# A change to a kernel

A Trainium2 kernel in raw Bass. Each change is traced through the code before it is run; then its result is given, and at the end why.

## The inputs

From the reference program:

~~~python
kernel_name = 'mk_prb_d1_jaxref_r8_9037d1'
_drawn_inputs = setup_inputs
def setup_inputs(seed: int=0):
    np.random.seed(seed)
    _w = jnp.asarray
    def _L0_attn_setup():
        import jax, jax.numpy as jnp
        import numpy as np
        EMBED_DIM = 128
        NUM_HEADS = 16
        HEAD_DIM = EMBED_DIM // NUM_HEADS
        BATCH = 2
        SEQ = 256
        NEG_INF = float('-inf')
        key = jax.random.key(seed)
        k1, k2, k3, k4, k5 = jax.random.split(key, 5)
        return {'query': jax.random.normal(k1, (BATCH, SEQ, EMBED_DIM), dtype=jnp.float32), 'key': jax.random.normal(k2, (BATCH, SEQ, EMBED_DIM), dtype=jnp.float32), 'value': jax.random.normal(k3, (BATCH, SEQ, EMBED_DIM), dtype=jnp.float32), 'in_proj_weight': jax.random.normal(k4, (3 * EMBED_DIM, EMBED_DIM), dtype=jnp.float32) * (1.0 / np.sqrt(EMBED_DIM)), 'out_proj_weight': jax.random.normal(k5, (EMBED_DIM, EMBED_DIM), dtype=jnp.float32) * (1.0 / np.sqrt(EMBED_DIM))}
    _L0_attn_in = _L0_attn_setup()
    def _L0_ffn_setup():
        import jax, jax.numpy as jnp
        import numpy as np
        H, I, E_ROUTED, TOP_K = (128, 352, 7, 2)
        B, S = (4, 256)
        def _expert(h, g, u, d):
            return jnp.einsum('...i,hi->...h', jax.nn.silu(h @ g.T) * (h @ u.T), d)
        key = jax.random.key(seed)
        ks = jax.random.split(key, 10)
        sc = 0.02
        return {'x': jax.random.normal(ks[0], (B, S, H), dtype=jnp.float32), 'sg': jax.random.normal(ks[1], (I, H), dtype=jnp.float32) * sc, 'su': jax.random.normal(ks[2], (I, H), dtype=jnp.float32) * sc, 'sd': jax.random.normal(ks[3], (H, I), dtype=jnp.float32) * sc, 'rg': jax.random.normal(ks[4], (E_ROUTED, I, H), dtype=jnp.float32) * sc, 'ru': jax.random.normal(ks[5], (E_ROUTED, I, H), dtype=jnp.float32) * sc, 'rd': jax.random.normal(ks[6], (E_ROUTED, H, I), dtype=jnp.float32) * sc, 'wr': jax.random.normal(ks[7], (E_ROUTED, H), dtype=jnp.float32) * sc, 'rb': jnp.zeros((E_ROUTED,), dtype=jnp.float32)}
    _L0_ffn_in = _L0_ffn_setup()
    _d = {'L0_attn_query': _L0_attn_in['query'], 'L0_attn_key': _L0_attn_in['key'], 'L0_attn_value': _L0_attn_in['value'], 'L0_attn_in_proj_weight': _L0_attn_in['in_proj_weight'], 'L0_attn_out_proj_weight': _L0_attn_in['out_proj_weight'], 'L0_ffn_sg': _L0_ffn_in['sg'], 'L0_ffn_su': _L0_ffn_in['su'], 'L0_ffn_sd': _L0_ffn_in['sd'], 'L0_ffn_rg': _L0_ffn_in['rg'], 'L0_ffn_ru': _L0_ffn_in['ru'], 'L0_ffn_rd': _L0_ffn_in['rd'], 'L0_ffn_wr': _L0_ffn_in['wr'], 'L0_ffn_rb': _L0_ffn_in['rb']}
    _x0 = _d['L0_attn_query']
    _d['L0_attn_query'] = jax.random.normal(jax.random.fold_in(jax.random.key(seed), 1), (16, 256, 128), dtype=_x0.dtype)
    del _x0
    return _d
def setup_inputs(seed=0):
    import zlib
    import numpy as np
    out = dict(_drawn_inputs(seed))
    spreads = {'L0_ffn_rb': (0.0, 0.8)}
    factors = {'L0_ffn_sg': 5.812,
     'L0_ffn_su': 5.644,
     'L0_ffn_sd': 5.678,
     'L0_ffn_rg': 8.0,
     'L0_ffn_ru': 8.0,
     'L0_ffn_rd': 8.0,
     'L0_ffn_wr': 8.0}
    for name, (base, spread) in spreads.items():
        noise = np.random.default_rng([zlib.crc32(name.encode()), seed]).standard_normal(out[name].shape)
        drawn = base * np.exp(spread * noise) if base else spread * noise
        out[name] = jnp.asarray(drawn.astype(out[name].dtype))
    for name, factor in factors.items():
        out[name] = (out[name] * factor).astype(out[name].dtype)
    return out
~~~

## The kernel

This version passes the check below. Parts that the changes do not touch are left out, as marked.

~~~python
import itertools
from contextlib import ExitStack
import numpy as np
import concourse.bass as bass
from concourse import mybir
F32 = mybir.dt.float32
F32R = mybir.dt.float32r
BF16 = mybir.dt.bfloat16
I32 = mybir.dt.int32
U32 = mybir.dt.uint32
ALU = mybir.AluOpType
ACT = mybir.ActivationFunctionType
AX = mybir.AxisListType
NB, SEQ, EMB = 16, 256, 128
HEADS, HD = 16, 8
QUADS = 4
NQ = NB * QUADS
TILES = NB * SEQ // 128
EXPERTS, INNER = 8, 352
ROUTED, TOPK = EXPERTS - 1, 2
TS = 512
NR = (TOPK * NB * SEQ + ROUTED * (TS - 1)) // TS
NSH = NB * SEQ // TS
NT = NR + NSH
SUB = TS // 128
MS = [128, 128, 96]
MT = len(MS)
W_U, W_D, WC = INNER, 2 * INNER, 2 * INNER + MT * 128
PIECE = EXPERTS * WC // NB
TPX = EXPERTS * INNER // 128
WT = 3 * 128
N_MS = 6
N_PREP = 8
LAG = 2
ROW = EMB + 1
NXG, NYS = 7, 4
R_MAX = 96
NEG = -1e30
SCALE = float(HD) ** -0.5
EPS = 1e-5
C_ID, C_MASK, C_LT, C_COL, C_THR, C_IDX, C_TRI = 0, 128, 256, 384, 388, 396, 396 + NR
C_ROW = C_TRI + ROUTED * ROUTED + 1
C_ALL = C_ROW + TILES
S_IN, S_V, S_R, S_OUT, S_ALL = 0, 256, 384, 392, 520
def constants():
    c = np.zeros((128, C_ALL), np.float32)
    p = np.arange(128)
    c[:, C_ID:C_ID + 128] = np.eye(128)
    c[:, C_MASK:C_MASK + 128] = np.where(p[:, None] >= p[None, :], 0.0, NEG)
    c[:, C_LT:C_LT + 128] = p[:, None] < p[None, :]
    for h in range(4):
        c[:R_MAX, C_COL + h] = p[:R_MAX] % 32 // HD == h
# ... lines 53 to 56 left out
    t = np.arange(TILES)
    c[:, C_ROW:C_ROW + TILES] = t // SUB * TS + SUB * p[:, None] + t % SUB
    return c
def piece_loads(b):
# ... lines 61 to 82 left out
LOADED = list(itertools.accumulate(16 * len(piece_loads(b)) for b in range(NB)))
def build(nc, x_d, small_d, rb_d, w_d, const_d, out_d):
    with ExitStack() as ctx:
        def sb(name, shape, dt=F32):
            return ctx.enter_context(nc.sbuf_tensor("sb_" + name, shape, dt))
        def sem(name):
            return ctx.enter_context(nc.semaphore(name))
        x_sb = sb("x_sb", [128, TILES, 128])
        xn_all = sb("xn_all", [128, TILES, ROW])
# ... lines 92 to 95 left out
        const = sb("const", [128, C_ALL])
# ... lines 97 to 103 left out
        wd = nc.dram_tensor("wd", (EXPERTS * 128, 2 * WC), F32).ap()
        xs_d = nc.dram_tensor("xs", (NR * TS, ROW), F32).ap()
        ys_d = nc.dram_tensor("ys", (TOPK * NB * SEQ, EMB), F32).ap()
        qk_d = nc.dram_tensor("qk", (NB * 3 * 128, 512), F32).ap()
        work = sb("work", [128, 4096])
        ring = sb("ring", [128, 3072], F32R)
        P = [work[:, 1536 * k:1536 * k + 1536] for k in range(2)]
# ... lines 111 to 133 left out
        warm = sb("warm", [128, 3])
        stage = sb("stage", [128, PIECE])
        w_hi = sb("w_hi", [128, PIECE], F32R)
        w_lo = sb("w_lo", [128, PIECE], F32R)
        rt_buf = sb("rt_buf", [128, 7, 8 * TILES])
        r_a, r_b, r_c, m_0, m_2, m_1, cum = [rt_buf[:, k, :].rearrange("p (e t) -> p e t", t=TILES) for k in range(7)]
        r_s = sb("r_s", [128, 6, TILES])
        selb = sb("selb", [128, ROUTED * TILES], BF16)
        r_e = sb("r_e", [128, 4, 8])
        wt = sb("wt", [128, TOPK, TILES])
        posu = sb("posu", [128, TOPK, TILES], U32)
        etab = sb("etab", [128, NR], I32)
        wb = [sb(f"wb{k}", [128, 2 * WC], F32R) for k in range(3)]
        xn_flat = xn_all[:, :, :].rearrange("p t e -> p (t e)")
        xg = [xn_flat[:, SUB * ROW * k:SUB * ROW * (k + 1)].rearrange("p (j e) -> p j e", j=SUB) for k in range(NXG)]
        s_b = [work[:, 512 * k:512 * k + 512] for k in range(2)]
        hf = [work[:, 1024 + 512 * k:1536 + 512 * k] for k in range(2)]
        ysb = [work[:, 2048 + 512 * k:2560 + 512 * k] for k in range(2)]
        v_flat = v_all[:, :, :].rearrange("p t e -> p (t e)")
        yst = [v_flat[:, 512 * k:512 * k + 512] for k in range(NYS)]
        hh = [ring[:, 512 * k:512 * k + 512] for k in range(2)]
        hl = [ring[:, 1024 + 512 * k:1536 + 512 * k] for k in range(2)]
        half = [[kz[k][:, 2 * a:2 * a + 2, :].rearrange("p a b -> p (a b)") for a in range(2)] for k in range(4)]
        xth, xtl = [half[k][0] for k in range(2)], [half[k][1] for k in range(2)]
        oh, ol = [half[2 + k][0] for k in range(2)], [half[2 + k][1] for k in range(2)]
        yg = [[v_all[:, 16 + 8 * a + SUB * k:16 + 8 * a + SUB * k + SUB, :] for k in range(TOPK)] for a in range(2)]
        ids = xn_all[:, :, EMB].bitcast(U32)
        ps = ctx.enter_context(nc.psum_tensor("ps", [128, 8, 512], F32))
        S0, J, X = ps[:, 0, :], ps[:, 6, :], ps[:, 7, :]
        S1 = ps[:, 1:3, :]
        T0 = ps[:, 3:5, :].rearrange("p b c -> p (b c)")
        T1 = ps[:, 5, :]
        TX = [ps[:, k, 0:256] for k in range(3)]
        VB = [ps[:, 3 + k, 0:272] for k in range(3)]
        G, U, Y = [ps[:, k, :] for k in (0, 1)], [ps[:, k, :] for k in (2, 3)], [ps[:, k, :] for k in (4, 5)]
        XT, YT = ps[:, 6, :], ps[:, 7, :]
        s_in = [sem(f"s_in{k}") for k in range(4)]
        s_sml = sem("s_sml")
        s_cst = sem("s_cst")
        s_zero = sem("s_zero")
        s_prep = sem("s_prep")
        s_std = sem("s_std")
        s_ms = sem("s_ms")
        names = ("proj qh ql kza kzd S1 S0 maxa maxb mhi mx Mt q4b ST0 ST1 ea eb sel PV OT T rc nm "
                 "xn xT xh xl V va lg tT oT wcp wsp wld rs idb var0 var rt rx selb id0 id1 cnts cnt pos tabs "
                 "G U s mul hh hl dn Yc YT yo xgT xth xtl oh ol res ob out")
        s = {n: sem("s_" + n) for n in names.split()}
        s_qk = [sem(f"s_qk{k}") for k in range(4)]
        s_qd = sem("s_qd")
        s_wd = sem("s_wd")
        s_disp = sem("s_disp")
        s_wb = [sem(f"s_wb{k}") for k in range(3)]
        s_xg = [sem(f"s_xg{k}") for k in range(NXG)]
        s_ys = [sem(f"s_ys{k}") for k in range(NYS)]
        s_yg = [sem(f"s_yg{k}") for k in range(2)]
        x_v = x_d.rearrange("b (s p) e -> p (b s) e", p=128)
        w_v = w_d.rearrange("p (t m c) -> p t m c", t=TPX, m=3)
        out_v = out_d.rearrange("b (s p) e -> p (b s) e", p=128)
        N_COUNT = 11
        N_SEND = 24
        STEPS = range(-8, NQ + 3)
        def quad(n):
            return n // 4, n % 4
        def isq(n):
            return 0 <= n < NQ
        def isb(b):
            return 0 <= b < NB
        def build_kz(eng, n, heads, event):
            _, j = quad(n)
# ... lines 203 to 216 left out
        def _(sp):
            for k in range(4):
                sp.dma_start(x_sb[:, 8 * k:8 * k + 8, :], x_v[:, 8 * k:8 * k + 8, :]).then_inc(s_in[k], 16)
                if k == 0:
                    sp.dma_start(small[:, :], small_d).then_inc(s_sml, 16)
                    sp.dma_start(const[:, :], const_d).then_inc(s_cst, 16)
                    sp.dma_start(rb[:, :], rb_d.partition_broadcast(128)).then_inc(s_cst, 16)
            sp.wait_ge(s_ms, N_MS)
            sp.dma_start(xs_d.rearrange("(p r) e -> p (r e)", p=128).rearrange("p (a c) -> p a c", c=SUB * ROW),
                         w_hi[:, 0:SUB * ROW].bitcast(F32).unsqueeze(1).to_broadcast([128, NR, SUB * ROW])).then_inc(s_zero, 16)
            def store_piece(b):
                e, part = b // 2, b % 2
                sp.wait_ge(s["wsp"], b + 1)
                for k, src in enumerate((w_hi, w_lo)):
                    c0 = WC * k + PIECE * part
                    sp.dma_start(wd[128 * e:128 * e + 128, c0:c0 + PIECE], src[:, :].bitcast(F32)).then_inc(s_wd, 16)
            for n in STEPS:
# ... lines 234 to 247 left out
                if j == 3 and isb(b + 2):
                    sp.wait_ge(s["ql"], b + 3)
                    for r, q, k in ((0, qk_h, qk_h), (1, qk_l, qk_h), (2, qk_h, qk_l)):
                        row = (b + 2) * 384 + 128 * r
                        for a, z, src in ((0, 512, q),) if q is k else ((0, 256, q), (256, 512, k)):
                            sp.dma_start(qk_d[row:row + 128, a:z], src[:, a:z].bitcast(F32)).then_inc(s_qd, 16)
                if j == 0 and isb(b + 1):
                    store_piece(b + 1)
# ... lines 256 to 259 left out
            def load_weights(i):
                if i > NR:
                    return
                if i >= 3:
                    sp.wait_ge(s["dn"], MT * (i - 2))
                if i < NR:
                    e = sp.value_load(etab[0:1, i:i + 1], min_val=0, max_val=ROUTED - 1)
                    rows = wd[bass.ds(e * 128, 128), :]
                else:
                    rows = wd[ROUTED * 128:EXPERTS * 128, :]
                sp.dma_start(wb[i % 3][:, :].bitcast(F32), rows).then_inc(s_wb[i % 3], 16)
            def load_tokens(i):
                if i >= NR:
                    return
                if i >= NXG:
                    k = i - NXG
                    sp.wait_ge(s_ys[k % NYS], SUB * 16 * (k // NYS + 1))
                sp.dma_start(xg[i % NXG], xs_d[TS * i:TS * i + TS, :].rearrange("(p j) e -> p j e", j=SUB))\
                    .then_inc(s_xg[i % NXG], 16)
            def load_results(c):
                if c >= NSH:
                    return
                if c >= 2:
                    sp.wait_ge(s["ob"], c - 1)
                for k in range(TOPK):
                    row = k * NB * SEQ + TS * c
                    sp.dma_start(yg[c % 2][k], ys_d[row:row + TS, :].rearrange("(p j) e -> p j e", j=SUB))\
                        .then_inc(s_yg[c % 2], 16)
            sp.wait_ge(s["tabs"], 1)
            sp.wait_ge(s_wd, NB * 32)
            load_weights(0)
            sp.wait_ge(s_disp, TOPK * TILES * 16)
            sp.wait_ge(s["lg"], NB)
            for i in range(3):
                load_tokens(i)
            for i in range(1, 3):
                load_weights(i)
            for i in range(NR):
                load_tokens(i + 3)
                load_weights(i + 3)
            for k in range(NYS):
                sp.wait_ge(s_ys[k], SUB * 16 * len(range(k, NR, NYS)))
            for c in range(2):
                load_results(c)
            for c in range(NSH):
                sp.wait_ge(s["ob"], c + 1)
                sp.dma_start(out_v[:, SUB * c:SUB * c + SUB, :], x_sb[:, SUB * c:SUB * c + SUB, :]).then_inc(s["out"], 16)
                load_results(c + 2)
            sp.wait_ge(s["out"], NSH * 16)
        @block.gpsimd
        def _(pool):
            pool.memset(w_hi[:, :].bitcast(F32), 1.0).then_inc(s_ms, 1)
            for buf in mexp:
                pool.memset(buf[:, :, :].bitcast(F32), 0.0).then_inc(s_ms, 1)
            pool.memset(ones_b[:, :], 1.0).then_inc(s_ms, 1)
            pool.memset(v_sb[:, :, :, :], 0.0).then_inc(s_ms, 1)
            pool.wait_ge(s_ms, N_MS - 1)
            pool.memset(v_sb[:, :, :, HD:HD + 1], 1.0).then_inc(s_ms, 1)
            for f in range(NB):
                if f % 4 == 0:
                    pool.wait_ge(s["rs"], f // 4 + 1)
                for t in (2 * f, 2 * f + 1):
                    last = pool.tensor_scalar(xn_all[:, t, 0:EMB], x_sb[:, t, :], mv[:, t, 0:1], rstd[:, t:t + 1],
                                              ALU.subtract, ALU.mult)
                last.then_inc(s["xn"], 1)
            def send(k, t):
                pool.indirect_dma_start(out=xs_d, out_offset=bass.IndirectOffsetOnAxis(ap=posu[:, k, t:t + 1], axis=0),
                                        in_=xn_all[:, t, :], in_offset=None).then_inc(s_disp, 16)
            for n in STEPS:
                b, j = quad(n)
                if j == 0 and isb(b):
                    if b == 0:
                        pool.wait_ge(s["lg"], NB)
                        pool.wait_ge(s_ms, N_MS)
                    if isq(n - 1):
# ... lines 335 to 362 left out
                if N_SEND <= n < N_SEND + TILES:
                    k, t = divmod(2 * (n - N_SEND), TILES)
                    if n == N_SEND:
                        pool.wait_ge(s["id0"], 1)
                        pool.wait_ge(s["pos"], 1)
                        pool.wait_ge(s_zero, 16)
                    if k == 1 and t == 0:
                        pool.wait_ge(s["id1"], 1)
                    send(k, t)
                    send(k, t + 1)
            def attention_low(c):
                pool.wait_ge(s["oh"], c + 1)
                if c >= 2:
                    pool.wait_ge(s["dn"], MT * (NR + c - 2) + 1)
                pool.tensor_tensor(ol[c % 2], o_all[:, c * TS:(c + 1) * TS], oh[c % 2].bitcast(F32),
                                   ALU.subtract).then_inc(s["ol"], 1)
            for i in range(NR):
                if i >= NR - 2:
                    attention_low(i - NR + 2)
                pool.wait_ge(s["yo"], i + 1)
                for j in range(SUB):
                    row = xg[i % NXG][:, j, EMB:ROW].bitcast(U32)
                    pool.indirect_dma_start(out=ys_d, out_offset=bass.IndirectOffsetOnAxis(ap=row, axis=0),
                                            in_=yst[i % NYS][:, EMB * j:EMB * j + EMB], in_offset=None,
                                            bounds_check=TOPK * NB * SEQ - 1, oob_is_err=False)\
                        .then_inc(s_ys[i % NYS], 16)
            for c in range(2, NSH):
                attention_low(c)
        @block.scalar
        def _(act):
            def load_table(k, function):
                act.activation(warm[:, k:k + 1], eps[:, :], function)
            act.wait_ge(s["var0"], 1)
            load_table(0, ACT.Sqrt)
            def deviations(k):
                act.wait_ge(s["var"], 2 * k + 2)
                act.activation(std[:, 8 * k:8 * k + 8], mv[:, 8 * k:8 * k + 8, 1], ACT.Sqrt, bias=eps[:, 0:1])\
                    .then_inc(s_std, 1)
            def values(f):
                act.wait_ge(s["V"], f + 1)
                both = VB[f % 3].rearrange("p (t c) -> p t c", t=2)
                act.activation(v_all[:, 2 * f:2 * f + 2, :], both[:, :, 0:128], ACT.Copy)
                act.activation(logit[:, :, 2 * f:2 * f + 2], both[:, :, 128:136].rearrange("p t e -> p e t"),
                               ACT.Copy).then_inc(s["lg"], 1)
            for k in range(4):
                deviations(k)
            load_table(1, ACT.Exp)
            for f in range(NB):
                act.wait_ge(s["xT"], f + 1)
                act.activation(xh_all[:, f * SEQ:(f + 1) * SEQ], TX[f % 3], ACT.Copy).then_inc(s["xh"], 1)
                if f:
                    values(f - 1)
            values(NB - 1)
            for n in STEPS:
# ... lines 417 to 433 left out
                if j == 1 and isb(b - 1):
                    act.wait_ge(s["tT"], b)
                    act.activation(o_all[:, (b - 1) * SEQ:b * SEQ], T1[:, 0:256], ACT.Copy).then_inc(s["oT"], 1)
                if isq(n - 1):
                    act.wait_ge(s["PV"], n)
# ... lines 439 to 446 left out
            def gate(u):
                m = MS[u % MT]
                act.wait_ge(s["G"], u + 1)
                if u >= 2:
                    act.wait_ge(s["mul"], u - 1)
                act.activation(s_b[u % 2][0:m, :], G[u % 2][0:m, :], ACT.Silu).then_inc(s["s"], 1)
            def high(u):
                m = MS[u % MT]
                act.wait_ge(s["mul"], u + 1)
                if u >= 2:
                    act.wait_ge(s["dn"], u - 1)
                act.activation(hh[u % 2][0:m, :], hf[u % 2][0:m, :], ACT.Copy).then_inc(s["hh"], 1)
            def tokens_high(i):
                if i >= NR:
                    return
                act.wait_ge(s["xgT"], i + 1)
                if i >= 2:
                    act.wait_ge(s["dn"], MT * (i - 1))
                act.activation(xth[i % 2], XT, ACT.Copy).then_inc(s["xth"], 1)
            def result(i):
                act.wait_ge(s["dn"], MT * (i + 1))
                if i >= 2:
                    act.wait_ge(s["YT"], i - 1)
                act.activation(ysb[i % 2], Y[i % 2], ACT.Copy).then_inc(s["Yc"], 1)
            act.wait_ge(s["PV"], NQ)
            tokens_high(0)
            for u in range(NT * MT + 3):
                i, m = u // MT, u % MT
                if u < NT * MT:
                    gate(u)
                if 1 <= u <= NT * MT:
                    high(u - 1)
                if m == 1 and i + 1 < NT:
                    tokens_high(i + 1)
                if m == 0 and NR <= i < NT:
                    c = i - NR
                    if c >= 2:
                        act.wait_ge(s["dn"], MT * (i - 1))
                    act.activation(oh[c % 2], o_all[:, c * TS:(c + 1) * TS], ACT.Copy).then_inc(s["oh"], 1)
                if m == 2 and i >= 1:
                    result(i - 1)
        @block.tensor
        def _(pe):
            def mm3(out, wh, wl, xh_, xl_, start, stop):
                pe.matmul(out, wh, xh_, start=start, stop=False, skip_group_check=True)
                pe.matmul(out, wh, xl_, start=False, stop=False, skip_group_check=True)
                return pe.matmul(out, wl, xh_, start=False, stop=stop, skip_group_check=True)
            pe.wait_ge(s_prep, N_PREP)
            pe.wait_ge(s["idb"], 1)
            pe.wait_ge(s_ms, N_MS)
            def values(f):
                pe.wait_ge(s["xl"], f + 1)
                if f >= 3:
                    pe.wait_ge(s["lg"], f - 2)
                for t in range(2):
                    cols = slice(f * SEQ + 128 * t, f * SEQ + 128 * t + 128)
                    for k, (lh, w) in enumerate(((xh_all, small_h), (xl_all, small_h), (xh_all, small_l))):
                        last = pe.matmul(VB[f % 3][:, 136 * t:136 * t + 136], lh[:, cols], w[:, S_V:S_R + 8],
                                         start=(t == 0 and k == 0), stop=(k == 2), skip_group_check=True)
                last.then_inc(s["V"], 1)
            for f in range(NB):
                pe.wait_ge(s["xn"], f + 1)
                if f >= 3:
# ... lines 510 to 515 left out
            values(NB - 1)
            pe.wait_ge(s["lg"], NB)
            pe.wait_ge(s["xl"], NB)
            for n in STEPS:
                b, j = quad(n)
# ... lines 521 to 616 left out
            pe.wait_ge(s["nm"], NQ)
            pe.wait_ge(s["oT"], NB)
            def weights(i):
                k = min(i, NR) % 3
                return wb[k][:, 0:WC], wb[k][:, WC:2 * WC]
            def tokens(i):
                if i < NR:
                    return xth[i % 2], xtl[i % 2]
                c = i - NR
                return xh_all[:, c * TS:(c + 1) * TS], xl_all[:, c * TS:(c + 1) * TS]
            def gate_up(u):
# ... lines 628 to 630 left out
                if m == 0 and i < NR:
                    pe.wait_ge(s["xth"], i + 1)
                    pe.wait_ge(s["xtl"], i + 1)
                if u >= 2:
                    pe.wait_ge(s["mul"], u - 1)
                wh, wl = weights(i)
                for o, w0, ev in ((U, W_U, "U"), (G, 0, "G")):
                    cols = slice(w0 + 128 * m, w0 + 128 * m + MS[m])
                    mm3(o[u % 2][0:MS[m], :], wh[:, cols], wl[:, cols], *tokens(i), True, True).then_inc(s[ev], 1)
            def down(u):
                i, m = u // MT, u % MT
                y = Y[i % 2]
                if m == 0 and i >= 2:
                    pe.wait_ge(s["Yc"], i - 1)
                if m == 0 and i >= NR:
                    pe.wait_ge(s["oh"], i - NR + 1)
                    pe.wait_ge(s["ol"], i - NR + 1)
                    mm3(y, small_h[:, S_OUT:S_OUT + 128], small_l[:, S_OUT:S_OUT + 128],
                        oh[(i - NR) % 2], ol[(i - NR) % 2], True, False)
                pe.wait_ge(s["hh"], u + 1)
                pe.wait_ge(s["hl"], u + 1)
                wh, wl = weights(i)
                rows, cols = slice(0, MS[m]), slice(W_D + 128 * m, W_D + 128 * m + 128)
                last = mm3(y, wh[rows, cols], wl[rows, cols], hh[u % 2][rows, :], hl[u % 2][rows, :],
                           m == 0 and i < NR, m == MT - 1)
                last.then_inc(s["dn"], 1)
            def tokens_in(i):
                if i >= NR:
                    return
                pe.wait_ge(s_xg[i % NXG], 16 * (i // NXG + 1))
                if i:
                    pe.wait_ge(s["xtl"], i)
                for k in range(SUB):
                    last = pe.transpose(XT[:, 128 * k:128 * k + 128], xg[i % NXG][:, k, 0:EMB], ident)
                last.then_inc(s["xgT"], 1)
            def result_out(i):
                pe.wait_ge(s["Yc"], i + 1)
                if i:
                    pe.wait_ge(s["yo"], i)
                for k in range(SUB):
                    last = pe.transpose(YT[:, 128 * k:128 * k + 128], ysb[i % 2][:, 128 * k:128 * k + 128], ident)
                last.then_inc(s["YT"], 1)
            tokens_in(0)
            for u in range(NT * MT + 4):
                i, m = u // MT, u % MT
                if u < NT * MT:
                    gate_up(u)
                if m == 1 and i + 1 < NT:
                    tokens_in(i + 1)
                if 2 <= u < NT * MT + 2:
                    down(u - 2)
                if m == 0 and i >= 2:
                    result_out(i - 2)
        @block.vector
        def _(dve):
            chain = [0]
            def link(ins, wait=True):
                chain[0] += 1
                ins.then_inc(s_prep, 1)
                if wait:
                    dve.wait_ge(s_prep, chain[0])
# ... lines 692 to 695 left out
            for k in range(4):
# ... lines 697 to 704 left out
                if k == 0:
# ... lines 706 to 709 left out
                    link(dve.tensor_copy(ident_r[:, :], ident), wait=False)
                    link(dve.tensor_copy(mask_b[:, :], const[:, C_MASK:C_MASK + 128]), wait=False)
                    link(dve.tensor_copy(lt_b[:, :], const[:, C_LT:C_LT + 128]), wait=False)
                    link(dve.tensor_copy(ident_b[:, :], ident), wait=False)
                    assert chain[0] == N_PREP
# ... lines 715 to 723 left out
            def routing():
                n = ROUTED
                cnt = 0
                def rt(ins):
                    nonlocal cnt
                    cnt += 1
                    ins.then_inc(s["rt"], 1)
                    dve.wait_ge(s["rt"], cnt)
                def over(ap):
                    return ap.unsqueeze(1).to_broadcast([128, n, TILES])
                def summed(out, ap):
                    rt(dve.tensor_reduce(out, ap[:, 0:n, :].rearrange("p e t -> p t e"), AX.X, ALU.add))
                a, b, c = r_a[:, 0:n, :], r_b[:, 0:n, :], r_c[:, 0:n, :]
                dve.tensor_copy(ids, const[:, C_ROW:C_ROW + TILES]).then_inc(s["id0"], 1)
                dve.wait_ge(s["lg"], NB)
                rt(dve.tensor_tensor(a, logit[:, 0:n, :], rb[:, 0:n].unsqueeze(2).to_broadcast([128, n, TILES]), ALU.add))
                rt(dve.tensor_reduce(r_s[:, 0, :], a.rearrange("p e t -> p t e"), AX.X, ALU.max))
# ... lines 741 to 746 left out
                rt(ins)
                summed(r_s[:, 1, :], r_a)
                rt(dve.reciprocal(r_s[:, 2, :], r_s[:, 1, :]))
                rt(dve.tensor_tensor(a, a, over(r_s[:, 2, :]), ALU.mult))
                yield
                for d in range(1, n):
                    rt(dve.tensor_tensor(r_c[:, 0:n - d, :], r_a[:, 0:n - d, :], r_a[:, d:n, :], ALU.is_ge))
                    rt(dve.tensor_tensor(r_b[:, d:n, :], r_b[:, d:n, :], r_c[:, 0:n - d, :], ALU.add))
                    rt(dve.tensor_tensor(r_b[:, 0:n - d, :], r_b[:, 0:n - d, :], r_c[:, 0:n - d, :], ALU.subtract))
                    if d % 2 == 0:
                        yield
                rt(dve.tensor_scalar(m_0[:, 0:n, :], b, 0.5, None, ALU.is_lt))
                rt(dve.tensor_scalar(m_2[:, 0:n, :], b, 1.5, None, ALU.is_lt))
                dve.tensor_copy(selb[:, :], rt_buf[:, 4, 0:n * TILES]).then_inc(s["selb"], 1)
                yield
                rt(dve.tensor_tensor(c, a, m_2[:, 0:n, :], ALU.mult))
                summed(r_s[:, 3, :], r_c)
                rt(dve.reciprocal(r_s[:, 4, :], r_s[:, 3, :]))
                rt(dve.tensor_tensor(m_1[:, 0:n, :], m_2[:, 0:n, :], m_0[:, 0:n, :], ALU.subtract))
                yield
                for k, m in enumerate((m_0, m_1)):
                    rt(dve.tensor_tensor(c, a, m[:, 0:n, :], ALU.mult))
                    summed(r_s[:, 5, :], r_c)
                    rt(dve.tensor_tensor(wt[:, k, :], r_s[:, 5, :], r_s[:, 4, :], ALU.mult))
                yield
                yield
                yield
                yield
                dve.wait_ge(s["cnts"], 1)
                f = n * TILES
                rt(dve.tensor_copy(rt_buf[:, 0, 0:f], J[:, 0:f]))
                dve.tensor_copy(rt_buf[:, 1, 0:f], J[:, f:2 * f]).then_inc(s["cnt"], 1)
                dve.wait_ge(s["cnt"], 1)
                yield
                src = r_b
                for step, dst in ((1, cum), (2, m_2), (4, cum), (8, m_2), (16, cum)):
                    rt(dve.tensor_tensor(dst[:, 0:n, step:], src[:, 0:n, step:], src[:, 0:n, 0:TILES - step], ALU.add))
                    rt(dve.tensor_copy(dst[:, 0:n, 0:step], src[:, 0:n, 0:step]))
                    src = dst
# ... lines 786 to 789 left out
                rt(dve.tensor_tensor(b, cum[:, 0:n, :], b, ALU.subtract))
                rt(dve.tensor_tensor(a, a, b, ALU.add))
                rt(dve.tensor_copy(total, cum[:, 0:n, TILES - 1]))
                over8 = rt_buf[:, 2, 0:8 * n].rearrange("p (e k) -> p e k", k=8)
# ... lines 794 to 808 left out
                rt(dve.tensor_reduce(rt_buf[:, 4, 0:NR], past, AX.X, ALU.add))
                dve.tensor_scalar(etab[:, :], rt_buf[:, 4, 0:NR], float(n - 1), None, ALU.min).then_inc(s["tabs"], 1)
                yield
                for k, m in enumerate((m_0, m_1)):
                    rt(dve.tensor_tensor(c, a, m[:, 0:n, :], ALU.mult))
                    summed(r_s[:, k, :], r_c)
                dve.tensor_copy(posu[:, :, :], r_s[:, 0:2, :]).then_inc(s["pos"], 1)
                yield
            route = routing()
            for n in STEPS:
                b, j = quad(n)
                if isq(n + 1):
# ... lines 821 to 823 left out
                    dve.tensor_reduce(negm[:, 1, :], S1.rearrange("p g (h k) -> p (g h) k", h=2), AX.X,
                                      ALU.max, negate=True).then_inc(s["maxa"], 1)
                    dve.wait_ge(s["S0"], n + 2)
                    dve.tensor_reduce(negm[:, 0, :], S0.rearrange("p (h k) -> p h k", h=4), AX.X,
                                      ALU.max, negate=True).then_inc(s["maxb"], 1)
                    slots = mexp[(j + 1) % 2][:, :, R_MAX:R_MAX + 8].rearrange("p t (h c) -> p t h c", c=2)
                    dve.wait_ge(s["maxa"], n + 2)
# ... lines 831 to 841 left out
                if isq(n - 2):
# ... lines 843 to 848 left out
                    dve.wait_ge(s["rc"], n - 1)
                    if j == 2 and isb(b - 1):
                        dve.wait_ge(s["tT"], b)
                    dve.tensor_tensor(on[:, :, 32 * j9:32 * j9 + 32].rearrange("p t (h d) -> p t h d", h=4),
                                      view[:, :, :, 0:HD], rden[:, :, :].unsqueeze(3).to_broadcast([128, 2, 4, HD]),
                                      ALU.mult).then_inc(s["nm"], 1)
                if isq(n + 1):
                    dve.wait_ge(s["Mt"], n + 2)
                    if isq(n - 1):
                        dve.wait_ge(s["ST1"], n)
                    dve.tensor_tensor(q4b[(j + 1) % 2], S0[:, 0:256], q4[(j + 1) % 4].bitcast(F32), ALU.add)\
                        .then_inc(s["q4b"], 1)
                if isq(n):
                    next(route, None)
                if n == N_SEND + TILES // 2 - 1:
                    dve.wait_ge(s_disp, TILES * 16)
                    dve.tensor_scalar(ids, const[:, C_ROW:C_ROW + TILES], float(NB * SEQ), None, ALU.add)\
                        .then_inc(s["id1"], 1)
            def tokens_low(i):
                if i >= NR:
                    return
                dve.wait_ge(s["xth"], i + 1)
                dve.tensor_tensor(xtl[i % 2], XT, xth[i % 2].bitcast(F32), ALU.subtract).then_inc(s["xtl"], 1)
            def product(u):
                m = MS[u % MT]
                dve.wait_ge(s["s"], u + 1)
                dve.wait_ge(s["U"], u + 1)
                if u >= 2:
                    dve.wait_ge(s["hh"], u - 1)
                    dve.wait_ge(s["hl"], u - 1)
                dve.tensor_tensor(hf[u % 2][0:m, :], U[u % 2][0:m, :], s_b[u % 2][0:m, :], ALU.mult)\
                    .then_inc(s["mul"], 1)
            def low(u):
                m = MS[u % MT]
                dve.wait_ge(s["hh"], u + 1)
                if u >= 2:
                    dve.wait_ge(s["dn"], u - 1)
                dve.tensor_tensor(hl[u % 2][0:m, :], hf[u % 2][0:m, :], hh[u % 2][0:m, :].bitcast(F32),
                                  ALU.subtract).then_inc(s["hl"], 1)
            def result(i):
                dve.wait_ge(s["YT"], i + 1)
                if i < NR:
                    if i >= NYS:
                        dve.wait_ge(s_ys[i % NYS], SUB * 16 * (i // NYS))
                    dve.tensor_copy(yst[i % NYS], YT).then_inc(s["yo"], 1)
                else:
                    rows = x_sb[:, SUB * (i - NR):SUB * (i - NR) + SUB, :]
                    dve.tensor_tensor(rows, YT.rearrange("p (t e) -> p t e", t=SUB), rows, ALU.add)\
                        .then_inc(s["yo"], 1)
            def mixed(c):
                dve.wait_ge(s_yg[c % 2], 16 * TOPK * (c // 2 + 1))
                dve.wait_ge(s["yo"], NR + c + 1)
                for k in range(TOPK):
                    for t in range(SUB * c, SUB * c + SUB):
                        last = dve.scalar_tensor_tensor(x_sb[:, t, :], yg[c % 2][k][:, t - SUB * c, :], wt[:, k, t:t + 1],
                                                        x_sb[:, t, :], ALU.mult, ALU.add)
                    if k == 0:
                        last.then_inc(s["res"], 1)
                        dve.wait_ge(s["res"], c + 1)
                last.then_inc(s["ob"], 1)
            tokens_low(0)
            done = 0
            for u in range(NT * MT + 4):
                i, m = u // MT, u % MT
                if u < NT * MT:
                    product(u)
                if m == 1 and i + 1 < NT:
                    tokens_low(i + 1)
                if 1 <= u <= NT * MT:
                    low(u - 1)
                if m == 0 and i >= 2:
                    result(i - 2)
                    if i - 2 - LAG >= NR:
                        mixed(done)
                        done += 1
            for c in range(done, NSH):
                mixed(c)
def kernel(**inputs):
    import concourse.bacc as bacc
    from concourse.bass_utils import run_bass_kernel_spmd
    f = {k.split("_", 1)[1]: np.asarray(v) for k, v in inputs.items()}
    gate = np.concatenate([f["ffn_sg"][None], f["ffn_rg"]]).reshape(TPX, 128, EMB).transpose(2, 0, 1)
    up = np.concatenate([f["ffn_su"][None], f["ffn_ru"]]).reshape(TPX, 128, EMB).transpose(2, 0, 1)
    down = np.concatenate([f["ffn_sd"][None], f["ffn_rd"]]).transpose(0, 2, 1).reshape(TPX, 128, EMB)
    w = np.concatenate([gate, up, down.transpose(1, 0, 2)], axis=2)
    small = np.concatenate([f["attn_in_proj_weight"].T, np.pad(f["ffn_wr"], ((0, 1), (0, 0))).T,
                            f["attn_out_proj_weight"].T], axis=1)
    arrays = {
        "x": np.ascontiguousarray(f["attn_query"]),
        "small": np.ascontiguousarray(small),
        "rb": np.pad(f["ffn_rb"], (0, 1)),
        "w": np.ascontiguousarray(w.reshape(128, TPX * WT)),
        "consts": constants(),
    }
    nc = bacc.Bacc("TRN2", target_bir_lowering=False, num_devices=1)
    aps = [nc.dram_tensor(k, a.shape, F32, kind="ExternalInput").ap() for k, a in arrays.items()]
    out = nc.dram_tensor("out", (NB, SEQ, EMB), F32, kind="ExternalOutput").ap()
    build(nc, *aps, out)
    return run_bass_kernel_spmd(nc, [arrays], core_ids=[0]).results[0]["out"]
~~~

## The check

Each version is built for the chip and then run in the instruction-level simulator with its race detector on. The run must end, and the outputs must be finite and agree with the reference within bounds. A version can fail by a data race, a semaphore race, a deadlock, NaN or inf, wrong values, a read of memory that it has not written, or a refusal by the build. The simulator fills memory that was never written with NaN and refuses most reads of bytes that still belong to an earlier tile.

## Change 1, to the kernel above

~~~diff
--- before.py
+++ after.py
@@ -25,14 +25,20 @@
 SUB = TS // 128
 MS = [128, 128, 96]
 MT = len(MS)
+MIXED = {MT * NR + u: c for c, u in enumerate((10, 13, 14, 16, 17, 19, 20, 22))}
+UPDATED = [0] * (2 * NSH)
+for _u in range(NT * MT + 4):
+    if _u % MT == 0 and _u // MT - 2 >= NR:
+        UPDATED[_u // MT - 2 - NR] = max(UPDATED) + 1
+    if _u in MIXED:
+        UPDATED[NSH + MIXED[_u]] = max(UPDATED) + 1
 W_U, W_D, WC = INNER, 2 * INNER, 2 * INNER + MT * 128
 PIECE = EXPERTS * WC // NB
 TPX = EXPERTS * INNER // 128
 WT = 3 * 128
 N_MS = 6
 N_PREP = 8
-LAG = 2
-ROW = EMB + 1
+ROW = EMB + 2
 NXG, NYS = 7, 4
 R_MAX = 96
 NEG = -1e30
@@ -140,7 +146,7 @@
         r_s = sb("r_s", [128, 6, TILES])
         selb = sb("selb", [128, ROUTED * TILES], BF16)
         r_e = sb("r_e", [128, 4, 8])
-        wt = sb("wt", [128, TOPK, TILES])
+        wt = sb("wt", [128, TILES])
         posu = sb("posu", [128, TOPK, TILES], U32)
         etab = sb("etab", [128, NR], I32)
         wb = [sb(f"wb{k}", [128, 2 * WC], F32R) for k in range(3)]
@@ -158,6 +164,7 @@
         oh, ol = [half[2 + k][0] for k in range(2)], [half[2 + k][1] for k in range(2)]
         yg = [[v_all[:, 16 + 8 * a + SUB * k:16 + 8 * a + SUB * k + SUB, :] for k in range(TOPK)] for a in range(2)]
         ids = xn_all[:, :, EMB].bitcast(U32)
+        gains = xn_all[:, :, EMB + 1]
         ps = ctx.enter_context(nc.psum_tensor("ps", [128, 8, 512], F32))
         S0, J, X = ps[:, 0, :], ps[:, 6, :], ps[:, 7, :]
         S1 = ps[:, 1:3, :]
@@ -176,7 +183,7 @@
         s_ms = sem("s_ms")
         names = ("proj qh ql kza kzd S1 S0 maxa maxb mhi mx Mt q4b ST0 ST1 ea eb sel PV OT T rc nm "
                  "xn xT xh xl V va lg tT oT wcp wsp wld rs idb var0 var rt rx selb id0 id1 cnts cnt pos tabs "
-                 "G U s mul hh hl dn Yc YT yo xgT xth xtl oh ol res ob out")
+                 "G U s mul hh hl dn Yc YT yo xgT xth xtl oh ol ysum ob out")
         s = {n: sem("s_" + n) for n in names.split()}
         s_qk = [sem(f"s_qk{k}") for k in range(4)]
         s_qd = sem("s_qd")
@@ -280,7 +287,7 @@
                 if c >= NSH:
                     return
                 if c >= 2:
-                    sp.wait_ge(s["ob"], c - 1)
+                    sp.wait_ge(s["ob"], UPDATED[NSH + c - 2])
                 for k in range(TOPK):
                     row = k * NB * SEQ + TS * c
                     sp.dma_start(yg[c % 2][k], ys_d[row:row + TS, :].rearrange("(p j) e -> p j e", j=SUB))\
@@ -302,9 +309,9 @@
             for c in range(2):
                 load_results(c)
             for c in range(NSH):
-                sp.wait_ge(s["ob"], c + 1)
+                load_results(c + 2)
+                sp.wait_ge(s["ob"], max(UPDATED[c], UPDATED[NSH + c]))
                 sp.dma_start(out_v[:, SUB * c:SUB * c + SUB, :], x_sb[:, SUB * c:SUB * c + SUB, :]).then_inc(s["out"], 16)
-                load_results(c + 2)
             sp.wait_ge(s["out"], NSH * 16)
         @block.gpsimd
         def _(pool):
@@ -381,13 +388,19 @@
                     attention_low(i - NR + 2)
                 pool.wait_ge(s["yo"], i + 1)
                 for j in range(SUB):
-                    row = xg[i % NXG][:, j, EMB:ROW].bitcast(U32)
+                    row = xg[i % NXG][:, j, EMB:EMB + 1].bitcast(U32)
                     pool.indirect_dma_start(out=ys_d, out_offset=bass.IndirectOffsetOnAxis(ap=row, axis=0),
                                             in_=yst[i % NYS][:, EMB * j:EMB * j + EMB], in_offset=None,
                                             bounds_check=TOPK * NB * SEQ - 1, oob_is_err=False)\
                         .then_inc(s_ys[i % NYS], 16)
+            def pairs(c):
+                pool.wait_ge(s_yg[c % 2], 16 * TOPK * (c // 2 + 1))
+                pool.tensor_tensor(yg[c % 2][0], yg[c % 2][0], yg[c % 2][1], ALU.add).then_inc(s["ysum"], 1)
             for c in range(2, NSH):
                 attention_low(c)
+                for u, k in MIXED.items():
+                    if u // MT == NR + c:
+                        pairs(k)
         @block.scalar
         def _(act):
             def load_table(k, function):
@@ -461,7 +474,7 @@
                     return
                 act.wait_ge(s["xgT"], i + 1)
                 if i >= 2:
-                    act.wait_ge(s["dn"], MT * (i - 1))
+                    act.wait_ge(s["G"], MT * (i - 1))
                 act.activation(xth[i % 2], XT, ACT.Copy).then_inc(s["xth"], 1)
             def result(i):
                 act.wait_ge(s["dn"], MT * (i + 1))
@@ -474,8 +487,6 @@
                 i, m = u // MT, u % MT
                 if u < NT * MT:
                     gate(u)
-                if 1 <= u <= NT * MT:
-                    high(u - 1)
                 if m == 1 and i + 1 < NT:
                     tokens_high(i + 1)
                 if m == 0 and NR <= i < NT:
@@ -485,6 +496,8 @@
                     act.activation(oh[c % 2], o_all[:, c * TS:(c + 1) * TS], ACT.Copy).then_inc(s["oh"], 1)
                 if m == 2 and i >= 1:
                     result(i - 1)
+                if u < NT * MT:
+                    high(u)
         @block.tensor
         def _(pe):
             def mm3(out, wh, wl, xh_, xl_, start, stop):
@@ -666,7 +679,10 @@
             def result_out(i):
                 pe.wait_ge(s["Yc"], i + 1)
                 if i:
-                    pe.wait_ge(s["yo"], i)
+                    if i <= NR:
+                        pe.wait_ge(s["yo"], i)
+                    else:
+                        pe.wait_ge(s["ob"], UPDATED[i - 1 - NR])
                 for k in range(SUB):
                     last = pe.transpose(YT[:, 128 * k:128 * k + 128], ysb[i % 2][:, 128 * k:128 * k + 128], ident)
                 last.then_inc(s["YT"], 1)
@@ -767,7 +783,7 @@
                 for k, m in enumerate((m_0, m_1)):
                     rt(dve.tensor_tensor(c, a, m[:, 0:n, :], ALU.mult))
                     summed(r_s[:, 5, :], r_c)
-                    rt(dve.tensor_tensor(wt[:, k, :], r_s[:, 5, :], r_s[:, 4, :], ALU.mult))
+                    rt(dve.tensor_tensor(wt[:, :] if k else gains, r_s[:, 5, :], r_s[:, 4, :], ALU.mult))
                 yield
                 yield
                 yield
@@ -862,8 +878,8 @@
                     next(route, None)
                 if n == N_SEND + TILES // 2 - 1:
                     dve.wait_ge(s_disp, TILES * 16)
-                    dve.tensor_scalar(ids, const[:, C_ROW:C_ROW + TILES], float(NB * SEQ), None, ALU.add)\
-                        .then_inc(s["id1"], 1)
+                    dve.tensor_scalar(ids, const[:, C_ROW:C_ROW + TILES], float(NB * SEQ), None, ALU.add)
+                    dve.tensor_copy(gains, wt[:, :]).then_inc(s["id1"], 1)
             def tokens_low(i):
                 if i >= NR:
                     return
@@ -885,44 +901,48 @@
                     dve.wait_ge(s["dn"], u - 1)
                 dve.tensor_tensor(hl[u % 2][0:m, :], hf[u % 2][0:m, :], hh[u % 2][0:m, :].bitcast(F32),
                                   ALU.subtract).then_inc(s["hl"], 1)
+            updates = 0
             def result(i):
+                nonlocal updates
                 dve.wait_ge(s["YT"], i + 1)
                 if i < NR:
                     if i >= NYS:
                         dve.wait_ge(s_ys[i % NYS], SUB * 16 * (i // NYS))
-                    dve.tensor_copy(yst[i % NYS], YT).then_inc(s["yo"], 1)
+                    weights = xg[i % NXG][:, :, EMB + 1:ROW].to_broadcast([128, SUB, EMB])
+                    dve.tensor_tensor(yst[i % NYS].rearrange("p (j e) -> p j e", j=SUB),
+                                      YT.rearrange("p (j e) -> p j e", j=SUB), weights, ALU.mult)\
+                        .then_inc(s["yo"], 1)
                 else:
-                    rows = x_sb[:, SUB * (i - NR):SUB * (i - NR) + SUB, :]
+                    c = i - NR
+                    rows = x_sb[:, SUB * c:SUB * c + SUB, :]
+                    if UPDATED[NSH + c] < UPDATED[c]:
+                        dve.wait_ge(s["ob"], UPDATED[NSH + c])
                     dve.tensor_tensor(rows, YT.rearrange("p (t e) -> p t e", t=SUB), rows, ALU.add)\
-                        .then_inc(s["yo"], 1)
+                        .then_inc(s["ob"], 1)
+                    updates += 1
+                    assert updates == UPDATED[c]
             def mixed(c):
-                dve.wait_ge(s_yg[c % 2], 16 * TOPK * (c // 2 + 1))
-                dve.wait_ge(s["yo"], NR + c + 1)
-                for k in range(TOPK):
-                    for t in range(SUB * c, SUB * c + SUB):
-                        last = dve.scalar_tensor_tensor(x_sb[:, t, :], yg[c % 2][k][:, t - SUB * c, :], wt[:, k, t:t + 1],
-                                                        x_sb[:, t, :], ALU.mult, ALU.add)
-                    if k == 0:
-                        last.then_inc(s["res"], 1)
-                        dve.wait_ge(s["res"], c + 1)
-                last.then_inc(s["ob"], 1)
+                nonlocal updates
+                rows = x_sb[:, SUB * c:SUB * c + SUB, :]
+                dve.wait_ge(s["ysum"], c + 1)
+                if UPDATED[c] < UPDATED[NSH + c]:
+                    dve.wait_ge(s["ob"], UPDATED[c])
+                dve.tensor_tensor(rows, yg[c % 2][0], rows, ALU.add).then_inc(s["ob"], 1)
+                updates += 1
+                assert updates == UPDATED[NSH + c]
             tokens_low(0)
-            done = 0
             for u in range(NT * MT + 4):
                 i, m = u // MT, u % MT
                 if u < NT * MT:
                     product(u)
                 if m == 1 and i + 1 < NT:
                     tokens_low(i + 1)
-                if 1 <= u <= NT * MT:
-                    low(u - 1)
                 if m == 0 and i >= 2:
                     result(i - 2)
-                    if i - 2 - LAG >= NR:
-                        mixed(done)
-                        done += 1
-            for c in range(done, NSH):
-                mixed(c)
+                if u in MIXED:
+                    mixed(MIXED[u])
+                if u < NT * MT:
+                    low(u)
 def kernel(**inputs):
     import concourse.bacc as bacc
     from concourse.bass_utils import run_bass_kernel_spmd
~~~

### Trace

1. The diff in order.
   - New module tables `MIXED` and `UPDATED`. `ROW` goes 129 to 130 and `LAG` goes.
   - `wt` shrinks to `[128, TILES]`. `gains` names column 129 of `xn_all`.
   - Semaphore `res` becomes `ysum`.
   - SP: `load_results` waits on `ob` through `UPDATED`, and runs before the store's wait.
   - Pool: the index slice is `EMB:EMB + 1`; a new `pairs(c)` sums the two `yg` buffers.
   - ACT: `tokens_high` waits on `G` instead of `dn`; `high(u)` moves to the end of iteration u.
   - PE: `result_out` waits on `ob` past tile NR.
   - DVE: routing writes `gains` and `wt`; a gains copy joins the `id1` step; expert results are multiplied by the gain; `mixed` is one add; `low(u)` moves to the end; the trailing loop goes.

2. Sizes. NR = (8192 + 3577)//512 = 22, NSH = 8, NT = 30, so the shared part starts at u = 66. `xn_all` gains 32*4 = 128 bytes per partition and `wt` loses 128, so no net growth. WC = 1088 and PIECE = 544. The fill reads `w_hi[:, 0:SUB * ROW]`, 520 columns, which fits. `xs_d` per partition is 22*4*130 = 22*520 elements, an exact split. The seven `xg` buffers end at 3640 of 4160. Closed.

3. Are padding rows safe? The fill is 1.0, whose bits as an index are 0x3F800000, above `TOPK * NB * SEQ - 1`, and `oob_is_err=False` skips the row. Their gain is 1.0, finite. Every xs row has column 129 from the fill or from a dispatch.

4. Who writes `gains` before a send? Routing writes it with `rt(...)`, waited, before `pos` is incremented; Pool waits `pos` before the first send. For k = 1, DVE waits `s_disp` at 512. The first 32 sends give exactly 512, and the next send waits `id1`, so nothing else can fill the count. Then `ids` and `gains` are written, with the increment only on the second. The Trainium skill's TensorE page makes VectorE a strict FIFO, and its VectorE page describes the flush after each op; the write to `ids` precedes the signalling copy. `wt` was finished under an `rt` wait. The top choice (`m_0`) goes with gains first and k = 1 takes `wt`, matching the two dispatches. Parts of routing are left out; the printed lines never read `wt[:, k, :]` otherwise.

5. Expert scaling. `weights = xg[i % NXG][:, :, EMB + 1:ROW]` is [128, 4, 1], broadcast to [128, 4, 128]. `XT` block k is the transpose of token slot k, and `YT` block k returns it to partition p, slot k, so gain and row agree. One input is in PSUM, one in SBUF, legal. Is `xg` still tile i? `load_tokens(i + 7)` waits for scatter i on `s_ys`, which follows `yo` = i + 1, incremented by this multiply. The load itself reached PE by `s_xg`, and `YT` carries that on. Closed both ways.

6. `tokens_high(i)` waits `G` >= 3(i-1). The last reader of `xth[i % 2]` is `gate_up(3(i-1) - 1)`, whose `U` group is issued before its `G` group, and matmuls complete in order. Count 3(i-1) means both are done. For i = 2 the wait is 3, for i = 21 it is 60. `tokens_low` follows through `xth`, so `xtl` is covered. `XT` is still guarded by `xtl`.

7. Do the moved `high` and `low` form a cycle? At iteration u ACT does gate(u), then high(u) needing `mul` u+1 and `dn` u-1. DVE's product(u) needs gate(u) and `hh`, `hl` at u-1, from iteration u-2. `dn` u-1 is down(u-2), issued by PE in iteration u after gate_up(u), which needs only `mul` u-1. low(u) needs high(u). At u = 3i+1 tokens_high(i+1) needs PE's tokens_in(i+1), which needs `xtl` i+1 from iteration u-3; it precedes high(u), and tokens_low precedes low(u). At u = 3i+2 result(i-1) needs down(u-3), PE iteration u-1. At u = 3i DVE result(i-2) needs result_out(i-2), whose `Yc` came at ACT 3i-1. No cycle. `hf`, `hh`, `hl` and `s_b` keep their reuse waits.

8. `UPDATED` by hand. Shared results fall at u = 72, 75, 78, 81, 84, 87, 90, 93; mixed at 76, 79, 80, 82, 83, 85, 86, 88. Shared counts: 1, 2, 4, 7, 10, 13, 15, 16. Mixed counts: 3, 5, 6, 8, 9, 11, 12, 14. DVE's loop reaches 93 and places result before mixed, so the asserts hold. All eight mixed are inside the loop, so the removed tail loses nothing.

9. Row updates of `x_sb`: chunk 0 mixed waits `ob` 1; chunk 4 mixed is first (9), and result waits `ob` 9. Chunks 5, 6 and 7 likewise wait 11, 12 and 14. Stores wait 3, 5, 6, 8, 10, 13, 15, 16, the later of each pair. `ob` has one incrementing engine, in order. `result_out(23)` waits `ob` 1 and `result_out(29)` waits 15, each the previous reader of `YT`; `result_out(22)` waits `yo` 22, the last value there. Closed.

10. `pairs(c)` waits 32, 32, 64, 64 and so on; both loads of a chunk are counted in full, and the next pair on that semaphore is issued only after mixed(c). Could the load overwrite `yg[..][1]` while Pool reads it? mixed waits `ysum` c+1, raised after the Pool read, and the load waits mixed's `ob`. In place, each Q7 core touches its own partitions. Both operands are SBUF, legal for Pool.

11. Pool order: low(3), pairs 0; low(4), pairs 1, 2; low(5), pairs 3, 4; low(6), pairs 5, 6; low(7), pair 7. low(3) needs ACT iteration 75, before mixed at 76; low(7) needs 87, before 88. In reverse, low(4) is needed by PE at 80 and waits pairs 0, whose loads need only `s_ys`. low(5), for PE at 83, needs load 2, after u = 76. low(6), for 86, needs load 4, after 80. low(7), for 89, needs load 6, after 83.

12. SP: load 7 follows store 4 (`ob` 10, u = 84) and waits 11 (u = 85), ahead of mixed 7 at 88. Putting the load before store 5's wait on 13 keeps it clear. The final `s_ys` totals need scatter 21, after `yo` 22 at DVE 69, long before 76. No cycle.

13. Values: x + shared + attention + (g0*y0 + g1*y1), the same sum as before up to rounding.

14. Weighing: no step left a fault. The riskiest new access is the gain read from `xg` during the multiply; `sp.wait_ge(s_ys[k % NYS], SUB * 16 * (k // NYS + 1))` closes it. The Pool, SP and DVE chain around `pairs` was the likeliest deadlock, and it closes by the u numbers. What remains is hidden lines using the old layout. Forecast: it passes.

Verdict before the run: it passes the check (chance of passing: 88 in 100).

### Result

The version passed the check. It also gave the right result on a Trainium2 chip.

## Why change 1 passed

A near version deadlocked:

~~~text
DeadlockException: Deadlock detected!
simulate(): machine quiescent with 11 timeline(s) still parked — deadlock:
  Core 0: DVE waits for PL, PL waits for ACT, ACT waits for DVE.
  Core 0: DVE is stuck at I-10779 (EventSemaphore, just before kernel.py:931): s_ysum (Sem173) is 3 and must be >= 4. PL I-2165 (TensorTensor, kernel.py:398) would add 1, but comes 2 instructions after I-2162, where PL is stuck; 4 more instructions would add to it.
[cut]
~~~

From that version to this one:

~~~diff
--- before.py
+++ after.py
@@ -310,7 +310,7 @@
                 load_results(c)
             for c in range(NSH):
+                load_results(c + 2)
                 sp.wait_ge(s["ob"], max(UPDATED[c], UPDATED[NSH + c]))
                 sp.dma_start(out_v[:, SUB * c:SUB * c + SUB, :], x_sb[:, SUB * c:SUB * c + SUB, :]).then_inc(s["out"], 16)
-                load_results(c + 2)
             sp.wait_ge(s["out"], NSH * 16)
         @block.gpsimd
@@ -399,8 +399,7 @@
             for c in range(2, NSH):
                 attention_low(c)
-                if c >= 3:
-                    pairs(c - 3)
-            for c in range(NSH - 3, NSH):
-                pairs(c)
+                for u, k in MIXED.items():
+                    if u // MT == NR + c:
+                        pairs(k)
         @block.scalar
         def _(act):
~~~

The easiest place to break was Pool's in-order mix of `attention_low(c)` and `pairs(k)`. DVE's `mixed(3)` stands at u = 82 and waits `ysum` 4, so `pairs(3)` must come before any Pool wait that needs later DVE work. `if u // MT == NR + c` does this: 82 // 3 = 27 = 22 + 5, so `pairs(3)` follows `attention_low(5)`, whose `oh` 6 comes from ACT iteration 81.

The near version ran `pairs(c - 3)`, so `pairs(3)` followed `attention_low(6)`. That waits `oh` 7, issued by ACT at u = 84. Before it, ACT must pass `high(83)`, which waits `mul` 84 from DVE's `product(83)`, behind the parked `mixed(3)`. The message gives the same ring (DVE, PL, ACT, DVE), `s_ysum` at 3 needing 4, the TensorTensor two instructions after Pool's stop, and four more that would add: `pairs` 4 to 7. The printed part of the message names neither Pool's nor ACT's semaphore; `oh` and `mul` are likely, from the code.

The rule comes from the code and the message: a wait in an in-order stream blocks every later increment of that stream.

The trace in hindsight. The forecast was right. Step 11 decided it: it placed each pair behind its `attention_low` and compared iterations, and those numbers recount. Step 8's sixteen counts also recount.

False words: step 7, `gate_up(u)` "needs only `mul` u-1"; for m = 0 it also waits `s_wb` where i <= NR, and `xth` and `xtl` at i + 1 where i < NR. `xth` and `xtl` come from iteration u-2, and the weights load waits at most for `dn` 3(i-2), from iteration u-5, so no cycle follows.

Step 12's "Putting the load before store 5's wait on 13 keeps it clear" is true, but the move was not needed: `ob` 13 comes at u = 87, already before `mixed(7)` at 88.

Step 4's hidden routing lines and step 14's doubt about hidden layout uses are settled for this run. Step 4 also leaned on a flush that the Trainium skill says is no visibility fence; the passes are not proof of that ordering.

To carry over. When work is moved to another engine's in-order queue among existing waits, find for each consumer wait the loop trip it stands in, and check that nothing queued ahead of its producer needs a later trip of the consumer.
